# A change to a kernel

A Trainium2 kernel in raw Bass. Each change is traced through the code before it is run; then its result is given, and at the end why.

## The inputs

The reference program's inputs, by name, type and shape:

~~~text
x: float32 [32, 128, 128]
ctx_1024: float32 [32, 128, 128]
mask_1_bf0: bool [1]
mask_BxS2_fk0: float32 [32, 128]
L0_xattn_Wq: float32 [128, 128]
L0_xattn_Wk: float32 [128, 128]
L0_xattn_Wv: float32 [128, 128]
L0_xattn_Wo: float32 [128, 128]
L0_ffn_g1: float32 [128]
L0_ffn_be1: float32 [128]
L0_ffn_mix_w: float32 [128, 128]
L0_ffn_mix_b: float32 [128]
L0_ffn_g2: float32 [128]
L0_ffn_be2: float32 [128]
L0_ffn_router_w: float32 [128, 8]
L0_ffn_w1: float32 [8, 128, 512]
L0_ffn_b1: float32 [8, 512]
L0_ffn_w2: float32 [8, 512, 128]
L0_ffn_b2: float32 [8, 128]
L1_xattn_Wq: float32 [128, 128]
L1_xattn_Wk: float32 [128, 128]
L1_xattn_Wv: float32 [128, 128]
L1_xattn_Wo: float32 [128, 128]
L1_ffn_w1: float32 [512, 128]
L1_ffn_b1: float32 [512]
L1_ffn_w2: float32 [128, 512]
L1_ffn_b2: float32 [128]
L2_xattn_Wq: float32 [128, 128]
L2_xattn_bq: float32 [128]
L2_xattn_Wk: float32 [8, 128]
L2_xattn_bk: float32 [8]
L2_xattn_Wv: float32 [8, 128]
L2_xattn_bv: float32 [8]
L2_xattn_Wo: float32 [128, 128]
L2_xattn_bo: float32 [128]
L2_ffn_m1: float32 [128, 64]
L2_ffn_m2: float32 [64, 8, 64]
L2_ffn_mb: float32 [8, 64]
L2_ffn_w1: float32 [128, 8, 64]
L2_ffn_w2: float32 [64, 8, 128]
L2_ffn_b2: float32 [128]
L3_xattn_w_input: float32 [1, 128]
L3_xattn_dot_scale: float32 [128]
L3_ffn_Wg: float32 [8, 128]
L3_ffn_W1: float32 [8, 128, 512]
L3_ffn_W2: float32 [8, 256, 128]
~~~

## The kernel

This version passes the check below. Parts that the changes do not touch are left out, as marked.

~~~python
import concourse.bass as bass
from concourse import mybir
from contextlib import ExitStack
import math
F32 = mybir.dt.float32
F32R = mybir.dt.float32r
BF16 = mybir.dt.bfloat16
F16 = mybir.dt.float16
FP8 = mybir.dt.float8e4
U32 = mybir.dt.uint32
ALU = mybir.AluOpType
ACT = mybir.ActivationFunctionType
AX = mybir.AxisListType
NB = 32
S = 128
D = 128
# ... lines 17 to 22 left out
DH = D // NH
# ... lines 24 to 32 left out
        self.eng, self.sem, self.base, self.n = eng, sem, 0, 0
    def start(self, base):
        self.base, self.n = base, 0
    def did(self, ins):
        ins.then_inc(self.sem, 1)
        self.n += 1
    def wait(self):
        self.eng.wait_ge(self.sem, self.base + self.n)
    def link(self, ins):
        self.did(ins)
        self.wait()
# ... lines 44 to 50 left out
def multi_head_attention(nc, core, name, wq, wk, wv, wo, rope=False, shared_kv=None,
# ... lines 52 to 57 left out
    if rope:
        K1, K2, X, Q1, Q2, V = range(6)
        PLACE = {V: 0, K1: 1, K2: 2, X: 3, Q1: 4, Q2: 5}
    else:
        K1, X, Q1, V = range(4)
# ... lines 63 to 77 left out
    with ctx:
        def sb(what, shape, dt):
            return ctx.enter_context(nc.sbuf_tensor(f"{name}_{what}", shape, dt))
        def pb(what, dt=F32):
            return ctx.enter_context(nc.psum_tensor(f"{name}_{what}", [128, 2048 // mybir.dt.size(dt)], dt))
# ... lines 83 to 245 left out
        def values(eng, g, p):
# ... lines 247 to 253 left out
            dst = v_pad[p][:, :, :, 0:DH]
# ... lines 255 to 266 left out
        def _(pool):
# ... lines 268 to 333 left out
            else:
                first = own.n
                steps = 1 + 2 * 3
# ... lines 337 to 428 left out
        def _(dve):
# ... lines 430 to 443 left out
            def normalise(g, at, tiles=range(GB)):
                if tiles[0] == 0:
                    dve.wait_ge(rstd_done, g + 1)
                    dve.wait_ge(stats_done, g + 1)
                    if not (isinstance(g, int) and g == 0):
                        dve.wait_ge(prep_ready, U * (g - 1) + X + 1)
                for j in tiles:
                    last = dve.tensor_scalar(xn[:, j, :], core.x_tile(at * GB + j), mv[:, j, 0:1],
                                             rstd[:, j:j + 1], ALU.subtract, ALU.mult)
                if tiles[-1] == GB - 1:
                    last.then_inc(xn_done, 1)
            def rotate(g, use, dst, parts, split, written, copies, lead):
                first = use in (K1, Q1)
                table, into = (core.rope_cos, dst) if first else (core.rope_sin, rot_f)
# ... lines 458 to 588 left out
        def _(pe):
# ... lines 590 to 601 left out
            def scoresT(b, n, c):
# ... lines 603 to 606 left out
                for a in range(HQ):
                    h = c * HQ + a
                    dst = st_bank[c % 2][:, a * S:(a + 1) * S]
# ... lines 610 to 725 left out
    def __init__(self, core, sb, sem, own, per_group=1):
        self.core, self.own, self.per = core, own, per_group
# ... lines 728 to 753 left out
def names(nc, ctx, name):
    def sb(what, shape, dt=F32):
        return ctx.enter_context(nc.sbuf_tensor(f"{name}_{what}", shape, dt))
    def pb(what, dt=F32):
        return ctx.enter_context(nc.psum_tensor(f"{name}_{what}", [128, 2048 // mybir.dt.size(dt)], dt))
# ... lines 759 to 765 left out
class QuantisedFront:
    FC = 4
    def __init__(self, core, sb, sem, banks, w1T, b1, wq, bq):
        self.core, self.w1T, self.b1, self.wq, self.bq = core, w1T, b1, wq, bq
        self.h_bank, self.t_bank, self.y_bank = banks
# ... lines 771 to 777 left out
        self.h_ready = sem("front_h_ready")
# ... lines 779 to 786 left out
        own = Steps(pool, self.pool_own)
# ... lines 788 to 790 left out
    def dve(self, dve, hook):
        core, own_d = self.core, self.own_d
        own_d.eng = dve
        dve.sem_inc(self.x_added, START)
# ... lines 795 to 813 left out
    def act(self, act, hook):
        FC = self.FC
        def copy_xT(g):
            act.wait_ge(self.t_ready, g + 1)
            if g >= 2:
                act.wait_ge(self.h_ready, START + FC * (g - 1))
            act.copy(self.xnT[g % 2][:, :], self.t_bank[:, :]).then_inc(self.t_copied, 1)
        copy_xT(0)
        for g in range(NG):
            hook(g, 0)
            for f in range(FC):
                act.wait_ge(self.h_ready, START + FC * g + f + 1)
# ... lines 826 to 832 left out
    def pe(self, pe, hook):
        FC = self.FC
# ... lines 835 to 841 left out
        for started in (self.h_ready, self.y_ready):
            pe.sem_inc(started, START)
        turn(0)
        pe.sem_inc(self.h_done, 2)
        for g in range(NG):
            pe.wait_ge(self.t_copied, g + 1)
            for f in range(FC):
                pe.wait_ge(self.h_done, FC * g + f + 1)
                pe.matmul(self.h_bank[f % 2][:, :], self.w1T[:, f * 128:(f + 1) * 128], self.xnT[g % 2][:, :],
                          start=True, stop=True).then_inc(self.h_ready, 1)
# ... lines 852 to 854 left out
            pe.wait_ge(self.h_done, FC * (g + 1) + 2)
# ... lines 856 to 864 left out
def chosen_unit_ffn(nc, core, name, m1, m2b, w1, w2, b2, to_clear):
    FC, BL, W = 4, 8, 64
# ... lines 867 to 869 left out
    with ctx:
        sb, pb, sem = names(nc, ctx, name)
# ... lines 872 to 884 left out
        t_bank, o_bank, k_bank, y_bank = pb("t_bank"), pb("o_bank"), pb("k_bank"), pb("y_bank")
# ... lines 886 to 934 left out
        def _(dve):
            own_d.eng = dve
            dve.sem_inc(h_done, START)
# ... lines 938 to 940 left out
            def normalise(g, at):
                if not first(g):
                    dve.wait_ge(t_ready, g)
                norm.apply(dve, g, [core.x_tile(at * GB + j) for j in range(GB)],
                           [xn[:, j, :] for j in range(GB)]).then_inc(xn_done, 1)
            def mark(b, q):
# ... lines 947 to 949 left out
                dve.tensor_reduce(top[q][:, :], blocks(l_bank[q]), AX.X, ALU.max).then_inc(top_red, 1)
                dve.wait_ge(top_red, b + 1)
                dve.tensor_tensor(blocks(tops[q]), blocks(l_bank[q]), top[q][:, :, None].to_broadcast([S, BL, W]),
                                  ALU.is_equal).then_inc(tops_done, 1)
# ... lines 954 to 959 left out
            def add_x(b):
                dve.wait_ge(y_ready, CREDIT + b)
                dve.tensor_tensor(core.x_tile(b - 1), core.x_tile(b - 1), y_bank[:, 0:D], ALU.add).then_inc(x_added, 1)
# ... lines 963 to 982 left out
        def _(act):
# ... lines 984 to 993 left out
            def copy_tops(b):
# ... lines 995 to 997 left out
                act.copy(topsT[:, :], o_bank16[:, 0:FC * S]).then_inc(oT_copied, 1)
# ... lines 999 to 1017 left out
        def _(pe):
# ... lines 1019 to 1064 left out
            pe.sem_inc(oT_ready, START)
            pe.sem_inc(y_ready, CREDIT)
# ... lines 1067 to 1086 left out
class OneHeadFront:
    def __init__(self, core, sb, sem, banks, w_in, dot_scale):
        self.core, self.w_in, self.dot_scale = core, w_in, dot_scale
        self.t_bank, self.a_bank, self.p_bank, self.y_bank = banks
# ... lines 1091 to 1121 left out
        core = self.core
# ... lines 1123 to 1145 left out
    def dve(self, dve, hook):
        core, own_d, norm = self.core, self.own_d, self.norm
        own_d.eng = dve
        dve.sem_inc(self.x_added, START)
        tiles = lambda g: [core.x_tile(g * GB + j) for j in range(GB)]
        def normalise(g):
            if g >= 1:
                dve.wait_ge(self.t_ready, g)
            norm.apply(dve, g, tiles(g), [self.xn[:, j, :] for j in range(GB)]).then_inc(self.xn_done, 1)
# ... lines 1155 to 1189 left out
    def act(self, act, hook):
# ... lines 1191 to 1206 left out
        act.sem_inc(self.exp_done, GB)
        act.sem_inc(self.p_copied, START)
# ... lines 1209 to 1220 left out
    def pe(self, pe, hook):
# ... lines 1222 to 1228 left out
        def logits(g):
# ... lines 1230 to 1234 left out
            for j in range(GB):
                dst = self.a_bank[:, j * S:(j + 1) * S]
# ... lines 1237 to 1256 left out
        for started in (self.p_ready, self.y_ready):
            pe.sem_inc(started, START)
# ... lines 1259 to 1269 left out
def routed_ffn(nc, core, name, w1, w1_loaded, w2_dram, b1, router_w, norms, mix_w, mix_b_dram, b2_dram, slots_in, slots_out, late):
    NE, FC = 8, w2_dram.shape[2]
    PARTS = [(0, 2), (2, 4)]
    RT = 8
    NR = NB // RT
    CT = RT * S
    REGION = CT
    UT = 256
    unit_counts = [2 * (last - first) * CT // UT + NE - 1 for first, last in PARTS]
    first_units = [sum(unit_counts[:p]) for p in range(len(PARTS) + 1)]
    NU = max(unit_counts)
# ... lines 1281 to 1287 stand in the diff
    FORWARD = 5
    RING = 16
    HB = 3
# ... lines 1291 to 1295 left out
    with ctx:
        sb, pb, sem = names(nc, ctx, name)
        w2 = sb("w2", [128, NE * FC * D])
# ... lines 1299 to 1328 left out
        base = sb("base", [S, NR + 1, NE])
        begins = sb("begins", [S, len(PARTS), NE])
# ... lines 1331 to 1333 left out
        terms = sb("terms", [S, len(PARTS), 3, NE])
        weighed = sb("weighed", [S, 3, 2 * RT, NE])
        chosen = sb("chosen", [S, 3, 2, RT])
        index = sb("index", [S, 2, NB], U32)
        yg, gates, index_out = late.rows, late.gates, late.index
        MOST = CT * max(last - first for first, last in PARTS) // UT
        steps = sb("steps", [S, MOST])
        upto = sb("upto", [S, NE, NE])
        held = sb("held", [S, NE])
        lim = sb("lim", [S, NE])
        square = sb("square", [S, NE, MOST])
        units = sb("units", [S, NE])
        ends = sb("ends", [S, NE])
        passed = sb("passed", [S, NU, NE])
        which = sb("which", [S, NU])
        begun = sb("begun", [S, NU])
        row = sb("row", [S, NU])
        expert_of = sb("expert_of", [S, last_unit], U32)
# ... lines 1352 to 1358 stand in the diff
        y_bank = pb("y_bank")
        x_bank = pb("x_bank")
        t_bank = [pb(f"t_bank{i}") for i in range(2)]
# ... lines 1362 to 1385 left out
        table_done = sem("table_done")
# ... lines 1387 to 1391 left out
        w1_copied = sem("w1_copied")
        h_ready = sem("h_ready")
        a_done = sem("a_done")
        y_ready = sem("y_ready")
        y_copied = sem("y_copied")
        y_stored = [sem(f"y_stored{i}") for i in range(BUF)]
        gathered = [sem(f"gathered{i}") for i in range(RING)]
        x_added = sem("x_added")
        mix_done = sem("mix_done")
        mix_b_loaded = sem("mix_b_loaded")
        z_added = sem("z_added")
# ... lines 1403 to 1408 stand in the diff
            def load(u):
                p = part_of_unit[u]
                if u == first_units[p]:
                    sp.wait_ge(table_done, p + 1)
# ... lines 1413 to 1415 left out
                at = sp.value_load(row_of[0:1, u:u + 1], min_val=0, max_val=slots_in.shape[0] - UT)
                sp.dma_start(xe[u % XBUF][:, :, :], slots_in[bass.ds(at, UT), :].rearrange("(p j) d -> p j d", j=2))\
                    .then_inc(x_loaded[u % XBUF], 16)
            def store(u):
                p = part_of_unit[u]
                sp.wait_ge(y_copied, u + 1)
                at = (u - first_units[p]) * UT
                sp.dma_start(slots_out[p][at:at + UT, :].rearrange("(p j) d -> p j d", j=2), ye[u % BUF][:, :, :])\
                    .then_inc(y_stored[u % BUF], 16)
# ... lines 1425 to 1427 left out
            for p, (first, last) in enumerate(PARTS):
                region = slots_in[first * NE * REGION:last * NE * REGION, :].rearrange("(e n) d -> e n d", e=NE)
                sp.dma_start(region[:, 0:UT, :].rearrange("e (p j) d -> p e (j d)", j=2),
# ... lines 1431 to 1439 left out
            for i in range(BUF):
                sp.wait_ge(y_stored[i], 16 * len(range(i, last_unit, BUF)))
        @block.gpsimd
        def _(pool):
# ... lines 1444 to 1460 left out
            def scatter(c, begin, end):
                if begin == 0:
                    pool.wait_ge(index_done, c + 1)
                for i in range(begin, end):
                    before = 2 * RT * (c - PARTS[part_of_chunk[c]][0]) + i
                    if c >= 2 and before and i % 4 == 0:
                        pool.wait_ge(scattered[part_of_chunk[c]], 16 * before)
                    b, k = c * RT + i // 2, i % 2
                    pool.indirect_dma_start(
                        out=slots_in[:, :], out_offset=bass.IndirectOffsetOnAxis(index[:, k, b:b + 1], 0),
                        in_=r[:, b, :], in_offset=None).then_inc(scattered[part_of_chunk[c]], 16)
            def gather(p):
                pool.wait_ge(out_rows_done, p + 1)
                for i in range(BUF):
                    pool.wait_ge(y_stored[i], 16 * len(range(i, first_units[p + 1], BUF)))
                for b in range(PARTS[p][0] * RT, PARTS[p][1] * RT):
                    pool.wait_ge(y_copied, first_units[p + 1] + b - PARTS[p][0] * RT)
                    if b >= RING:
                        pool.wait_ge(x_added, b - RING + 1)
                    for k in range(2):
                        pool.indirect_dma_start(
                            out=yg[:, b % RING, k, :], out_offset=None, in_=slots_out[p][:, :],
                            in_offset=bass.IndirectOffsetOnAxis(index_out[:, k, b:b + 1], 0))\
# ... lines 1484 to 1489 left out
            scatter(0, 0, 8)
            inverse_deviation(1)
            scatter(0, 8, 2 * RT)
            scale_of_z(2)
            scatter(1, 0, 10)
# ... lines 1495 to 1503 stand in the diff
        def _(dve):
            own = Steps(dve, dve_own)
            over_e = lambda v: v[:, :, None].to_broadcast([S, RT, NE])
# ... lines 1507 to 1513 left out
            def scale(g):
                dve.wait_ge(scale_done, g // 2 + 1)
                for b in range(g * GB, (g + 1) * GB):
                    last = dve.tensor_scalar(z[:, b % RT, :], core.x_tile(b), mv_x[:, b, 0:1],
                                             scale_z[g // 2 % 2][:, b % RT:b % RT + 1], ALU.subtract, ALU.mult)
                last.then_inc(z_done, 1)
            def mix(g):
# ... lines 1521 to 1530 left out
                dve.sem_inc(z_added, 1)
# ... lines 1532 to 1539 left out
            def add_x1(g):
                own.did(dve.tensor_tensor(core.x_group(g), core.x_group(g),
                                          x1[:, half(g), :].rearrange("t b d -> t (b d)"), ALU.add))
            def normalise(g):
                dve.wait_ge(rstd_done, g // 2 + 1)
                for b in range(g * GB, (g + 1) * GB):
                    last = dve.tensor_scalar(r[:, b, :], x1[:, b % RT, :], mv_1[:, b % RT, 0:1],
                                             rstd_1[:, b % RT:b % RT + 1], ALU.subtract, ALU.mult)
                last.then_inc(r_done, 1)
            def below_max(c):
# ... lines 1550 to 1552 left out
                dve.tensor_tensor(lg[:, :, :], logits, over_e(lmax[:, :]), ALU.subtract).then_inc(l_done, 1)
# ... lines 1554 to 1561 left out
            def choose_first(c):
                dve.wait_ge(e_done, c + 1)
                own.link(dve.tensor_reduce(psum_[:, :], pr[:, :, :], AX.X, ALU.add))
# ... lines 1565 to 1573 left out
            def locate(c):
# ... lines 1575 to 1577 left out
                before = begins[:, p, :] if c == PARTS[p][0] else base[:, c, :]
                own.did(dve.tensor_tensor(place[:, :, :], earlier[:, 0:RT, :],
                                          before[:, None, :].to_broadcast([S, RT, NE]), ALU.add))
                own.link(dve.tensor_tensor(base[:, c + 1, :], before, earlier[:, RT, :], ALU.add))
                own.link(dve.tensor_tensor(placed[:, :, :, :], pick[:, :, chunk(c), :],
# ... lines 1583 to 1624 stand in the diff
                                              pick[:, k:k + 1, chunk(c), :].to_broadcast([S, 3, RT, NE]),
                                              terms[:, part_of_chunk[c], :, None, :].to_broadcast([S, 3, RT, NE]), ALU.mult))
                own.wait()
                own.link(dve.tensor_reduce(chosen[:, :, :, :].rearrange("t c k b -> t c (k b)"), weighed[:, :, :, :],
                                           AX.X, ALU.add))
                own.did(dve.tensor_tensor(chosen[:, 0, :, :], chosen[:, 0, :, :], slot[:, :, chunk(c)], ALU.add))
                own.link(dve.tensor_tensor(chosen[:, 1, :, :], slot[:, :, chunk(c)], chosen[:, 1, :, :], ALU.is_ge))
                own.link(dve.tensor_tensor(chosen[:, 2, :, :], chosen[:, 1, :, :], chosen[:, 2, :, :], ALU.mult))
                own.link(dve.tensor_tensor(index_out[:, :, chunk(c)], chosen[:, 0, :, :], chosen[:, 2, :, :], ALU.add))
                if c + 1 == PARTS[part_of_chunk[c]][1]:
                    dve.sem_inc(out_rows_done, 1)
# ... lines 1636 to 1650 stand in the diff
                dve.wait_ge(gathered[b % RING], 32 * (b // RING + 1))
                own.link(dve.scalar_tensor_tensor(core.x_tile(b), yg[:, b % RING, 0, :], gates[:, 0, b:b + 1],
                                                  core.x_tile(b), ALU.mult, ALU.add))
                dve.scalar_tensor_tensor(core.x_tile(b), yg[:, b % RING, 1, :], gates[:, 1, b:b + 1],
# ... lines 1655 to 1660 left out
            own.did(dve.tensor_scalar(iota_less[:, :], core.iota8[:, :], -float(NE), None, ALU.add))
            for p, (first, last) in enumerate(PARTS):
                own.did(dve.tensor_scalar(begins[:, p, :], core.iota8[:, :], float((last - first) * REGION),
                                          float(first * NE * REGION), ALU.mult, ALU.add))
            own.did(dve.tensor_scalar(steps[:, :], core.iota_units[:, 0:MOST], float(UT), None, ALU.mult))
            own.did(dve.tensor_tensor(upto[:, :, :], core.iota8[:, None, :].to_broadcast([S, NE, NE]),
                                      core.iota8[:, :, None].to_broadcast([S, NE, NE]), ALU.is_le))
# ... lines 1668 to 1675 left out
            dve.sem_inc(mix_done, 1)
            scale(0)
            scale(1)
            for c in range(HEAD):
# ... lines 1680 to 1682 left out
                add_x1(2 * c)
                add_x1(2 * c + 1)
                statistics(2 * c + 2)
                normalise(2 * c)
                normalise(2 * c + 1)
# ... lines 1688 to 1693 left out
                if c + 1 < HEAD:
                    scale(2 * c + 3)
                locate(c)
# ... lines 1697 to 1707 stand in the diff
                    if since == 0:
                        scale(2 * c)
                        scale(2 * c + 1)
# ... lines 1711 to 1738 stand in the diff
                            add_result(b)
        @block.scalar
        def _(act):
# ... lines 1742 to 1756 left out
            def copy_x(u):
                act.wait_ge(u_ready, u + 1)
                if u >= 3:
                    act.wait_ge(h_ready, 2 * (u - 2))
                act.activation(xT[u % 3][:, :], x_bank[:, 0:UT], ACT.Identity, scale=g2[:, 0:1], bias=be2[:, 0:1])\
                    .then_inc(x_copied, 1)
            def activate(u):
                act.wait_ge(table_done, part_of_unit[u] + 1)
                e = act.value_load(expert_of[0:1, u:u + 1], min_val=0, max_val=NE - 1)
                for q in range(2):
                    act.wait_ge(h_ready, 2 * u + q + 1)
# ... lines 1768 to 1786 left out
            for u in range(last_unit):
                if u + 1 < last_unit:
                    activate(u + 1)
                if u + 3 < last_unit:
                    copy_x(u + 3)
                for c in BEGIN:
                    since = u - BEGIN[c]
# ... lines 1794 to 1803 stand in the diff
            def turn_z(g):
                pe.wait_ge(z_done, g + 1)
                if g >= 2:
# ... lines 1807 to 1854 left out
            def hidden(u):
                pe.wait_ge(x_copied, u + 1)
                pe.wait_ge(w1_copied, u + 1)
                for q in range(2):
                    if 2 * u + q >= HB:
# ... lines 1860 to 1877 stand in the diff
            turn_z(1)
            mix(0)
            mix(1)
# ... lines 1881 to 1897 left out
            for u in range(last_unit):
                if u + 1 < last_unit:
                    hidden(u + 1)
                if u + 3 < last_unit:
                    turn_slots(u + 3)
                for c in BEGIN:
                    since = u - BEGIN[c]
                    if since == 1:
                        turn_z(2 * c)
# ... lines 1907 to 1916 stand in the diff
                        count(c)
                result(u)
    end_stage(nc, sem.all)
def capacity_ffn(nc, core, name, w1, w1_loaded, w2_dram, router_w, capacity, slots_in, slots_out, out, front):
    NE, FC = 8, w2_dram.shape[2]
    PARTS = CAPACITY_PARTS
    RT = 8
    NR = NB // RT
    CT = RT * S
    UT = 256
    unit_counts = [2 * (last - first) * CT // UT + NE - 1 for first, last in PARTS]
    first_units = [sum(unit_counts[:p]) for p in range(len(PARTS) + 1)]
    NU = max(unit_counts)
    last_unit = first_units[-1]
    MOST = CT * max(last - first for first, last in PARTS) // UT
    ADDS = {0: 21, 1: 40}
    BUF = 4
# ... lines 1934 to 1942 left out
    with ctx:
        sb, pb, sem = names(nc, ctx, name)
# ... lines 1945 to 1956 left out
        base = sb("base", [S, NR + 1, NE])
        begins = sb("begins", [S, len(PARTS), NE])
# ... lines 1959 to 1964 left out
        index = sb("index", [S, 2, NB], U32)
# ... lines 1966 to 1969 left out
        terms = sb("terms", [S, len(PARTS), 3, NE])
        weighed = sb("weighed", [S, 3, 2 * RT, NE])
        chosen = sb("chosen", [S, 3, 2, RT])
        steps = sb("steps", [S, MOST])
        upto = sb("upto", [S, NE, NE])
        kept = sb("kept", [S, 2, NE])
        held = sb("held", [S, NE])
        lim = sb("lim", [S, NE])
        square = sb("square", [S, NE, MOST])
        units = sb("units", [S, NE])
        ends = sb("ends", [S, NE])
        passed = sb("passed", [S, NU, NE])
        which = sb("which", [S, NU])
        begun = sb("begun", [S, NU])
        row = sb("row", [S, NU])
        expert_of = sb("expert_of", [S, last_unit], U32)
        row_of = sb("row_of", [S, last_unit], U32)
        xe = [sb(f"xe{i}", [S, 2, D]) for i in range(XBUF)]
        xT = [sb(f"xT{i}", [D, UT]) for i in range(3)]
        w1_u = [sb(f"w1_u{i}", [D, 2 * FC * 128]) for i in range(2)]
        act_h = [sb(f"act_h{i}", [128, FC * UT]) for i in range(2)]
        h = [sb(f"h{i}", [128, FC, UT]) for i in range(2)]
        ye = [sb(f"ye{i}", [S, 2, D]) for i in range(BUF)]
# ... lines 1993 to 1996 left out
        y_bank = pb("y_bank")
# ... lines 1998 to 2002 left out
        layer = front(sb, sem, (r_bank, h_bank[1], v_bank[1], y_bank))
# ... lines 2004 to 2015 left out
        table_done = sem("table_done")
# ... lines 2017 to 2021 left out
        w1_copied = sem("w1_copied")
# ... lines 2023 to 2027 left out
        y_copied = sem("y_copied")
        y_stored = [sem(f"y_stored{i}") for i in range(BUF)]
# ... lines 2030 to 2040 left out
        def _(sp):
            def load(u):
                p = part_of_unit[u]
                if u == first_units[p]:
                    sp.wait_ge(table_done, p + 1)
# ... lines 2046 to 2051 left out
            def store(u):
                p = part_of_unit[u]
                sp.wait_ge(y_copied, u + 1)
                at = (u - first_units[p]) * UT
                sp.dma_start(slots_out[p][at:at + UT, :].rearrange("(p j) d -> p j d", j=2), ye[u % BUF][:, :, :])\
                    .then_inc(y_stored[u % BUF], 16)
# ... lines 2058 to 2079 left out
        def _(pool):
# ... lines 2081 to 2107 left out
            for p, (first, last) in enumerate(PARTS):
                pool.wait_ge(out_rows_done, p + 1)
                for i in range(BUF):
                    pool.wait_ge(y_stored[i], 16 * len(range(i, first_units[p + 1], BUF)))
# ... lines 2112 to 2122 left out
        def _(dve):
# ... lines 2124 to 2134 left out
            def normalise(c):
                dve.wait_ge(rstd_done, c + 1)
                for b in range(c * RT, (c + 1) * RT):
                    last = dve.tensor_scalar(xn[:, b, :], core.x_tile(b), mv[:, b, 0:1], rstd[:, b:b + 1],
                                             ALU.subtract, ALU.mult)
                    if b % GB == GB - 1:
                        last.then_inc(xn_done, 1)
            def choose(c):
# ... lines 2143 to 2159 left out
                dve.tensor_tensor(diff[c % 2][:, :], top[:, 1, :], top[:, 0, :], ALU.subtract).then_inc(diff_done, 1)
            def locate(c):
                p = part_of_chunk[c]
                region = begins[:, p, :] if c == PARTS[p][0] else begun_at[:, c, :]
                dve.wait_ge(p_ready, c + 1 if c < 2 else NR)
# ... lines 2165 to 2187 left out
            def table(p):
                first, last = PARTS[p]
                n, at = unit_counts[p], first_units[p]
                per_u = lambda v: v[:, None, :].to_broadcast([S, n, NE])
                per_e = lambda v: v[:, :, None].to_broadcast([S, n, NE])
                numbers = core.iota_units[:, 0:n]
                hit = passed[:, 0:n, :]
                for i, c in enumerate((first, last)):
                    own.did(dve.tensor_scalar(kept[:, i, :], base[:, c, :], float(capacity), None, ALU.min))
                own.wait()
                own.link(dve.tensor_tensor(held[:, :], kept[:, 1, :], kept[:, 0, :], ALU.subtract))
                own.did(dve.tensor_scalar(lim[:, :], held[:, :], -float(UT), 0.0, ALU.add, ALU.max))
                own.link(dve.tensor_tensor(square[:, :, :], held[:, :, None].to_broadcast([S, NE, MOST]),
                                           steps[:, None, :].to_broadcast([S, NE, MOST]), ALU.is_gt))
                own.link(dve.tensor_reduce(units[:, :], square[:, :, :], AX.X, ALU.add))
                own.link(dve.tensor_tensor(square[:, :, 0:NE], upto[:, :, :],
                                           units[:, None, :].to_broadcast([S, NE, NE]), ALU.mult))
                own.link(dve.tensor_reduce(ends[:, :], square[:, :, 0:NE], AX.X, ALU.add))
                own.link(dve.tensor_tensor(hit, per_u(ends[:, :]), per_e(numbers), ALU.is_le))
                own.link(dve.tensor_reduce(which[:, 0:n], hit[:, :, 0:NE - 1], AX.X, ALU.add))
                own.link(dve.tensor_tensor(hit, hit, per_u(ends[:, :]), ALU.mult))
                own.link(dve.tensor_reduce(begun[:, 0:n], hit[:, :, 0:NE - 1], AX.X, ALU.max))
                own.did(dve.tensor_copy(expert_of[:, at:at + n], which[:, 0:n]))
                own.did(dve.tensor_tensor(begun[:, 0:n], numbers, begun[:, 0:n], ALU.subtract))
                own.link(dve.tensor_tensor(hit, per_u(core.iota8[:, :]), per_e(which[:, 0:n]), ALU.is_equal))
                own.link(dve.tensor_tensor(hit, hit, per_u(lim[:, :]), ALU.mult))
                own.link(dve.tensor_reduce(row[:, 0:n], hit, AX.X, ALU.add))
                own.did(dve.tensor_scalar(which[:, 0:n], which[:, 0:n], float((last - first) * CT),
                                          float(first * NE * CT), ALU.mult, ALU.add))
                own.link(dve.scalar_tensor_tensor(row[:, 0:n], begun[:, 0:n], float(UT), row[:, 0:n], ALU.mult, ALU.min))
                own.link(dve.tensor_tensor(row[:, 0:n], row[:, 0:n], which[:, 0:n], ALU.add))
                own.link(dve.tensor_copy(row_of[:, at:at + n], row[:, 0:n]))
                own.did(dve.scalar_tensor_tensor(terms[:, p, 2, :], units[:, :], float(UT), lim[:, :], ALU.mult, ALU.subtract))
                own.did(dve.tensor_tensor(terms[:, p, 1, :], lim[:, :], begins[:, p, :], ALU.add))
                own.link(dve.tensor_tensor(terms[:, p, 0, :], ends[:, :], units[:, :], ALU.subtract))
                own.did(dve.tensor_scalar(terms[:, p, 2, :], terms[:, p, 2, :], -float(UT), None, ALU.add))
                own.link(dve.scalar_tensor_tensor(terms[:, p, 0, :], terms[:, p, 0, :], float(UT), begins[:, p, :],
                                                  ALU.mult, ALU.subtract))
                dve.sem_inc(table_done, 1)
            def out_rows(c):
                p = part_of_chunk[c]
                for k in range(2):
                    own.did(dve.tensor_tensor(weighed[:, :, k * RT:(k + 1) * RT, :],
                                              pick[:, k:k + 1, chunk(c), :].to_broadcast([S, 3, RT, NE]),
                                              terms[:, p, :, None, :].to_broadcast([S, 3, RT, NE]), ALU.mult))
                own.wait()
                own.link(dve.tensor_reduce(chosen[:, :, :, :].rearrange("t c k b -> t c (k b)"), weighed[:, :, :, :],
                                           AX.X, ALU.add))
                own.did(dve.tensor_tensor(chosen[:, 0, :, :], chosen[:, 0, :, :], slot[:, :, chunk(c)], ALU.add))
                own.link(dve.tensor_tensor(chosen[:, 1, :, :], slot[:, :, chunk(c)], chosen[:, 1, :, :], ALU.is_ge))
                own.link(dve.tensor_tensor(chosen[:, 2, :, :], chosen[:, 1, :, :], chosen[:, 2, :, :], ALU.mult))
                own.link(dve.tensor_tensor(chosen[:, 0, :, :], chosen[:, 0, :, :], chosen[:, 2, :, :], ALU.add))
                own.link(dve.tensor_scalar(index_out[:, :, chunk(c)], chosen[:, 0, :, :], float(unit_counts[p] * UT - 1), 0.0,
                                           ALU.min, ALU.max))
                if c + 1 == PARTS[p][1]:
                    dve.sem_inc(out_rows_done, 1)
            def copy_w1(u):
                dve.wait_ge(table_done, part_of_unit[u] + 1)
                e = dve.value_load(expert_of[0:1, u:u + 1], min_val=0, max_val=NE - 1)
                if u >= 2:
                    dve.wait_ge(v_ready, u - 1)
                dve.tensor_copy(w1_u[u % 2][:, :], w1[:, bass.ds(e * (2 * FC * 128), 2 * FC * 128)]).then_inc(w1_copied, 1)
# ... lines 2250 to 2320 left out
        def _(act):
# ... lines 2322 to 2339 left out
            def copy_x(u):
# ... lines 2341 to 2343 left out
                act.copy(xT[u % 3][:, :], t_bank[u % 2][:, 0:UT]).then_inc(x_copied, 1)
# ... lines 2345 to 2349 left out
            def copy_y(u):
                act.wait_ge(y_ready, u + 1)
                if u >= BUF:
                    act.wait_ge(y_stored[u % BUF], 16 * (u // BUF))
                act.copy(ye[u % BUF][:, :, :].rearrange("p j d -> p (j d)"), y_bank[:, 0:2 * D])\
                    .then_inc(y_copied, 1)
# ... lines 2356 to 2367 left out
        def _(pe):
# ... lines 2369 to 2383 left out
            def count(c):
                pe.wait_ge(c_done, c + 1 if c < 2 else NR)
# ... lines 2386 to 2428 left out
            def hidden(u):
                p = u % 2
                pe.wait_ge(x_copied, u + 1)
                pe.wait_ge(w1_copied, u + 1)
# ... lines 2433 to 2468 left out
def program(nc, ap, out, stages=range(8)):
    core = Core()
    ctx = ExitStack()
    with ctx:
        def sb(what, shape, dt=F32):
            return ctx.enter_context(nc.sbuf_tensor(what, shape, dt))
# ... lines 2475 to 2478 left out
        core.x_tile = lambda b: x_sb[:, bass.ds((b + 1) * D, D)]
        core.wrapped = lambda g: g % NG
        core.x_group = lambda g: x_sb[:, bass.ds(g * GT + D, GT)]
        settled = ctx.enter_context(nc.semaphore("settled"))
        core.settle = lambda eng: eng.sem_inc(settled, 1)
        core.ctxT_dram, core.ctx_dram, core.mask_dram = ap["ctxT"], ap["ctx"], ap["mask"]
        core.q_scratch = [dram(f"q_scratch{i}", (2, 5, D, HALF), BF16) for i in range(2)]
        core.k_scratch = {n: [dram(f"k_scratch{n}_{i}", (2, 3, n, HALF), BF16) for i in range(2)] for n in (D, DH)}
# ... lines 2487 to 2491 left out
        core.ident = sb("ident", [128, 128])
        core.ident16 = sb("ident16", [128, 128], BF16)
        core.pick_head = sb("pick_head", [96, NH, S], BF16)
        core.pick_dram = dram("pick_rows", (S - COMBO, NH * HALF), BF16)
        core.rope_cos = sb("rope_cos", [D, S])
        core.rope_sin = sb("rope_sin", [D, S])
        core.minus_half = sb("minus_half", [128, 2 * GB])
        core.ones_row = sb("ones_row", [1, S])
        core.iota8 = sb("iota8", [S, 8])
        core.iota_units = sb("iota_units", [S, 64])
        core.earlier = sb("earlier", [S, S], BF16)
        wide_earlier = sb("wide_earlier", [S, S])
        core.ones16 = sb("ones16", [S, S], BF16)
        core.first_tie = sb("first_tie", [128, 128], BF16)
# ... lines 2506 to 2565 left out
        with nc.sbuf_tensor("narrow_pick", [S - COMBO, NH], F32) as narrow_pick,\
                nc.sbuf_tensor("wide_pick_head", [96, NH, S], F32) as wide_pick_head,\
                nc.sbuf_tensor("wide_pick", [S - COMBO, NH, HALF], BF16) as wide_pick, nc.Block() as block:
# ... lines 2569 to 2616 left out
        late.first, late.results = 16, routed_out[-1]
        late.rows, late.gates, late.index = (late_ctx.enter_context(nc.sbuf_tensor(f"late_{what}", shape, dt)) for what, shape, dt in (
# ... lines 2619 to 2664 left out
def laid_out(i):
# ... lines 2666 to 2685 left out
    row = lambda v: np.asarray(v).reshape(1, -1)
# ... lines 2687 to 2722 left out
~~~

## The check

Each version is built for the chip and then run in the instruction-level simulator with its race detector on. The run must end, and the outputs must be finite and agree with the reference within bounds. A version can fail by a data race, a semaphore race, a deadlock, NaN or inf, wrong values, a read of memory that it has not written, or a refusal by the build. The simulator fills memory that was never written with NaN and refuses most reads of bytes that still belong to an earlier tile.

## Change 1, to the kernel above

~~~diff
--- before.py
+++ after.py
@@ -1281,7 +1281,8 @@
     last_unit = first_units[-1]
     HEAD = 3
     BEGIN = {3: 0}
-    LAG = 9
+    LAG = 10
+    WBUF = 3
     ADDS = {0: 25}
     BUF = 4
     XBUF = 6
@@ -1352,7 +1353,7 @@
         row_of = sb("row_of", [S, last_unit], U32)
         xe = [sb(f"xe{i}", [S, 2, D]) for i in range(XBUF)]
         xT = [sb(f"xT{i}", [D, UT]) for i in range(3)]
-        w1_u = [sb(f"w1_u{i}", [D, FC * 128]) for i in range(2)]
+        w1_u = [sb(f"w1_u{i}", [D, FC * 128]) for i in range(WBUF)]
         h = [sb(f"h{i}", [128, FC, UT]) for i in range(2)]
         ye = [sb(f"ye{i}", [S, 2, D]) for i in range(BUF)]
         h_bank = [pb(f"h_bank{i}") for i in range(HB)]
@@ -1403,6 +1404,7 @@
         dve_own, pool_own = sem("dve_own"), sem("pool_own")
         block = ctx.enter_context(nc.Block())
         chunk = lambda c: slice(c * RT, (c + 1) * RT)
+        y_half = lambda u: y_bank[:, u % 2 * 2 * D:(u % 2 + 1) * 2 * D]
         half = lambda g: slice(g % 2 * GB, (g % 2 + 1) * GB)
         @block.sync
         def _(sp):
@@ -1495,9 +1497,9 @@
             inverse_deviation(2)
             scatter(1, 10, 2 * RT)
             scale_of_z(3)
-            scatter(2, 0, 8)
+            scatter(2, 0, 12)
             inverse_deviation(3)
-            scatter(2, 8, 2 * RT)
+            scatter(2, 12, 2 * RT)
             scatter(3, 0, 2 * RT)
             gather(0)
         @block.vector
@@ -1583,42 +1585,45 @@
                                            place[:, None, :, :].to_broadcast([S, 2, RT, NE]), ALU.mult))
                 own.link(dve.tensor_reduce(slot[:, :, chunk(c)], placed[:, :, :, :], AX.X, ALU.add))
                 dve.tensor_copy(index[:, :, chunk(c)], slot[:, :, chunk(c)]).then_inc(index_done, 1)
-            def table(p):
+            def table(p, pieces=(0, 1, 2)):
                 first, last = PARTS[p]
                 n, at = unit_counts[p], first_units[p]
                 per_u = lambda v: v[:, None, :].to_broadcast([S, n, NE])
                 per_e = lambda v: v[:, :, None].to_broadcast([S, n, NE])
                 numbers = core.iota_units[:, 0:n]
                 hit = passed[:, 0:n, :]
-                own.link(dve.tensor_tensor(held[:, :], base[:, last, :], begins[:, p, :], ALU.subtract))
-                own.did(dve.tensor_scalar(lim[:, :], held[:, :], -float(UT), 0.0, ALU.add, ALU.max))
-                own.link(dve.tensor_tensor(square[:, :, :], held[:, :, None].to_broadcast([S, NE, MOST]),
-                                           steps[:, None, :].to_broadcast([S, NE, MOST]), ALU.is_gt))
-                own.link(dve.tensor_reduce(units[:, :], square[:, :, :], AX.X, ALU.add))
-                own.link(dve.tensor_tensor(square[:, :, 0:NE], upto[:, :, :],
-                                           units[:, None, :].to_broadcast([S, NE, NE]), ALU.mult))
-                own.link(dve.tensor_reduce(ends[:, :], square[:, :, 0:NE], AX.X, ALU.add))
-                own.link(dve.tensor_tensor(hit, per_u(ends[:, :]), per_e(numbers), ALU.is_le))
-                own.link(dve.tensor_reduce(which[:, 0:n], hit[:, :, 0:NE - 1], AX.X, ALU.add))
-                own.link(dve.tensor_tensor(hit, hit, per_u(ends[:, :]), ALU.mult))
-                own.link(dve.tensor_reduce(begun[:, 0:n], hit[:, :, 0:NE - 1], AX.X, ALU.max))
-                own.did(dve.tensor_copy(expert_of[:, at:at + n], which[:, 0:n]))
-                own.did(dve.tensor_tensor(begun[:, 0:n], numbers, begun[:, 0:n], ALU.subtract))
-                own.link(dve.tensor_tensor(hit, per_u(core.iota8[:, :]), per_e(which[:, 0:n]), ALU.is_equal))
-                own.link(dve.tensor_tensor(hit, hit, per_u(lim[:, :]), ALU.mult))
-                own.link(dve.tensor_reduce(row[:, 0:n], hit, AX.X, ALU.add))
-                own.did(dve.tensor_scalar(which[:, 0:n], which[:, 0:n], float((last - first) * REGION),
-                                          float(first * NE * REGION), ALU.mult, ALU.add))
-                own.link(dve.scalar_tensor_tensor(row[:, 0:n], begun[:, 0:n], float(UT), row[:, 0:n], ALU.mult, ALU.min))
-                own.link(dve.tensor_tensor(row[:, 0:n], row[:, 0:n], which[:, 0:n], ALU.add))
-                own.link(dve.tensor_copy(row_of[:, at:at + n], row[:, 0:n]))
-                own.did(dve.scalar_tensor_tensor(terms[:, p, 2, :], units[:, :], float(UT), lim[:, :], ALU.mult, ALU.subtract))
-                own.did(dve.tensor_tensor(terms[:, p, 1, :], lim[:, :], begins[:, p, :], ALU.add))
-                own.link(dve.tensor_tensor(terms[:, p, 0, :], ends[:, :], units[:, :], ALU.subtract))
-                own.did(dve.tensor_scalar(terms[:, p, 2, :], terms[:, p, 2, :], -float(UT), None, ALU.add))
-                own.link(dve.scalar_tensor_tensor(terms[:, p, 0, :], terms[:, p, 0, :], float(UT), begins[:, p, :],
-                                                  ALU.mult, ALU.subtract))
-                dve.sem_inc(table_done, 1)
+                if 0 in pieces:
+                    own.link(dve.tensor_tensor(held[:, :], base[:, last, :], begins[:, p, :], ALU.subtract))
+                    own.did(dve.tensor_scalar(lim[:, :], held[:, :], -float(UT), 0.0, ALU.add, ALU.max))
+                    own.link(dve.tensor_tensor(square[:, :, :], held[:, :, None].to_broadcast([S, NE, MOST]),
+                                               steps[:, None, :].to_broadcast([S, NE, MOST]), ALU.is_gt))
+                    own.link(dve.tensor_reduce(units[:, :], square[:, :, :], AX.X, ALU.add))
+                    own.link(dve.tensor_tensor(square[:, :, 0:NE], upto[:, :, :],
+                                               units[:, None, :].to_broadcast([S, NE, NE]), ALU.mult))
+                    own.link(dve.tensor_reduce(ends[:, :], square[:, :, 0:NE], AX.X, ALU.add))
+                if 1 in pieces:
+                    own.link(dve.tensor_tensor(hit, per_u(ends[:, :]), per_e(numbers), ALU.is_le))
+                    own.link(dve.tensor_reduce(which[:, 0:n], hit[:, :, 0:NE - 1], AX.X, ALU.add))
+                    own.link(dve.tensor_tensor(hit, hit, per_u(ends[:, :]), ALU.mult))
+                    own.link(dve.tensor_reduce(begun[:, 0:n], hit[:, :, 0:NE - 1], AX.X, ALU.max))
+                    own.did(dve.tensor_copy(expert_of[:, at:at + n], which[:, 0:n]))
+                    own.did(dve.tensor_tensor(begun[:, 0:n], numbers, begun[:, 0:n], ALU.subtract))
+                if 2 in pieces:
+                    own.link(dve.tensor_tensor(hit, per_u(core.iota8[:, :]), per_e(which[:, 0:n]), ALU.is_equal))
+                    own.link(dve.tensor_tensor(hit, hit, per_u(lim[:, :]), ALU.mult))
+                    own.link(dve.tensor_reduce(row[:, 0:n], hit, AX.X, ALU.add))
+                    own.did(dve.tensor_scalar(which[:, 0:n], which[:, 0:n], float((last - first) * REGION),
+                                              float(first * NE * REGION), ALU.mult, ALU.add))
+                    own.link(dve.scalar_tensor_tensor(row[:, 0:n], begun[:, 0:n], float(UT), row[:, 0:n], ALU.mult, ALU.min))
+                    own.link(dve.tensor_tensor(row[:, 0:n], row[:, 0:n], which[:, 0:n], ALU.add))
+                    own.link(dve.tensor_copy(row_of[:, at:at + n], row[:, 0:n]))
+                    own.did(dve.scalar_tensor_tensor(terms[:, p, 2, :], units[:, :], float(UT), lim[:, :], ALU.mult, ALU.subtract))
+                    own.did(dve.tensor_tensor(terms[:, p, 1, :], lim[:, :], begins[:, p, :], ALU.add))
+                    own.link(dve.tensor_tensor(terms[:, p, 0, :], ends[:, :], units[:, :], ALU.subtract))
+                    own.did(dve.tensor_scalar(terms[:, p, 2, :], terms[:, p, 2, :], -float(UT), None, ALU.add))
+                    own.link(dve.scalar_tensor_tensor(terms[:, p, 0, :], terms[:, p, 0, :], float(UT), begins[:, p, :],
+                                                      ALU.mult, ALU.subtract))
+                    dve.sem_inc(table_done, 1)
             def out_rows(c):
                 for k in range(2):
                     own.did(dve.tensor_tensor(weighed[:, :, k * RT:(k + 1) * RT, :],
@@ -1636,15 +1641,15 @@
             def copy_w1(u):
                 dve.wait_ge(table_done, part_of_unit[u] + 1)
                 e = dve.value_load(expert_of[0:1, u:u + 1], min_val=0, max_val=NE - 1)
-                if u >= 2:
-                    dve.wait_ge(h_ready, 2 * (u - 1))
-                dve.tensor_copy(w1_u[u % 2][:, :], w1[:, bass.ds(e * (FC * 128), FC * 128)]).then_inc(w1_copied, 1)
+                if u >= WBUF:
+                    dve.wait_ge(h_ready, 2 * (u - WBUF + 1))
+                dve.tensor_copy(w1_u[u % WBUF][:, :], w1[:, bass.ds(e * (FC * 128), FC * 128)]).then_inc(w1_copied, 1)
                 return e
             def copy_y(u, e):
                 dve.wait_ge(y_ready, u + 1)
                 if u >= BUF:
                     dve.wait_ge(y_stored[u % BUF], 16 * (u // BUF))
-                dve.tensor_tensor(ye[u % BUF][:, :, :], y_bank[:, 0:2 * D].rearrange("t (j d) -> t j d", j=2),
+                dve.tensor_tensor(ye[u % BUF][:, :, :], y_half(u).rearrange("t (j d) -> t j d", j=2),
                                   b2[:, bass.ds(e * D, D)][:, None, :].to_broadcast([S, 2, D]), ALU.add)\
                     .then_inc(y_copied, 1)
             def add_result(b):
@@ -1697,11 +1702,11 @@
                 if c + 1 == PARTS[0][1]:
                     table(0)
                     dve.wait_ge(w1_loaded, 16 * NE)
-                    expert = {0: copy_w1(0), 1: copy_w1(1)}
+                    expert = {u: copy_w1(u) for u in range(WBUF)}
             dve.wait_ge(b2_loaded, 16)
             for u in range(last_unit):
-                if u + 2 < last_unit:
-                    expert[u + 2] = copy_w1(u + 2)
+                if u + WBUF < last_unit:
+                    expert[u + WBUF] = copy_w1(u + WBUF)
                 copy_y(u, expert[u])
                 for c in BEGIN:
                     since = u - BEGIN[c]
@@ -1711,28 +1716,22 @@
                     if since in (2, 3):
                         mix(2 * c + since - 2)
                         statistics_1(2 * c + since - 2)
-                    if since == 4:
-                        add_x1(2 * c)
-                        normalise(2 * c)
-                        add_x1(2 * c + 1)
-                        normalise(2 * c + 1)
-                    if since == 6:
+                    if since in (4, 5):
+                        add_x1(2 * c + since - 4)
+                        normalise(2 * c + since - 4)
+                    if since == 7:
                         below_max(c)
-                    if since == 7:
+                    if since == 8:
                         choose_first(c)
-                    if since == 8:
+                    if since == 9:
                         choose_second(c)
                     if since == LAG:
                         locate(c)
-                if u == BEGIN[NR - 1] + LAG + 1:
-                    table(1)
-                    out_rows(0)
-                if u == BEGIN[NR - 1] + LAG + 2:
-                    out_rows(1)
-                if u == BEGIN[NR - 1] + LAG + 12:
-                    out_rows(2)
-                if u == BEGIN[NR - 1] + LAG + 13:
-                    out_rows(3)
+                located = u - BEGIN[NR - 1] - LAG
+                if located in (1, 2, 3):
+                    table(1, (located - 1,))
+                if located in (4, 5, 10, 11):
+                    out_rows((4, 5, 10, 11).index(located))
                 for p in range(len(PARTS) - 1):
                     for b in range(PARTS[p][0] * RT, PARTS[p][1] * RT):
                         if u == ADDS[p] + b - PARTS[p][0] * RT:
@@ -1794,10 +1793,10 @@
                     if since == 1:
                         copy_n(2 * c)
                         copy_n(2 * c + 1)
-                    if since == 5:
+                    if since == 6:
                         copy_r(2 * c)
                         copy_r(2 * c + 1)
-                    if since == 6:
+                    if since == 7:
                         exponent(c)
         @block.tensor
         def _(pe):
@@ -1860,18 +1859,18 @@
                         pe.wait_ge(a_done, 2 * u + q - HB + 1)
                     for f in range(2 * q, 2 * q + 2):
                         dst = h_bank[(2 * u + q) % HB][:, f % 2 * UT:(f % 2 + 1) * UT]
-                        last = pe.matmul(dst, w1_u[u % 2][:, f * 128:(f + 1) * 128], xT[u % 3][:, :],
+                        last = pe.matmul(dst, w1_u[u % WBUF][:, f * 128:(f + 1) * 128], xT[u % 3][:, :],
                                          start=True, stop=True)
                     last.then_inc(h_ready, 1)
             def result(u):
                 pe.wait_ge(table_done, part_of_unit[u] + 1)
                 e = pe.value_load(expert_of[0:1, u:u + 1], min_val=0, max_val=NE - 1)
                 pe.wait_ge(a_done, 2 * u + 2)
-                if u >= 1:
-                    pe.wait_ge(y_copied, u)
+                if u >= 2:
+                    pe.wait_ge(y_copied, u - 1)
                 for j in range(2):
                     for f in range(FC):
-                        last = pe.matmul(y_bank[:, j * D:(j + 1) * D], h[u % 2][:, f, j * S:(j + 1) * S],
+                        last = pe.matmul(y_half(u)[:, j * D:(j + 1) * D], h[u % 2][:, f, j * S:(j + 1) * S],
                                          w2[:, bass.ds(e * (FC * D) + f * D, D)], start=(f == 0), stop=(f == FC - 1))
                 last.then_inc(y_ready, 1)
             turn_z(0)
@@ -1907,10 +1906,10 @@
                         turn_z(2 * c + 1)
                     if since in (2, 3):
                         mix(2 * c + since - 2)
-                    if since == 5:
+                    if since == 6:
                         turn_r(2 * c)
                         turn_r(2 * c + 1)
-                    if since == 6:
+                    if since == 7:
                         logits(2 * c)
                         logits(2 * c + 1)
                     if since == LAG:
~~~

### Trace

1. Diff in order.
   - Constants: `LAG` 9→10, `WBUF = 3`.
   - `w1_u` has three buffers instead of two.
   - `y_half(u)` picks fp32 columns `u % 2 * 2 * D` to `(u % 2 + 1) * 2 * D` of `y_bank`.
   - Pool queue: `scatter(2, ...)` splits at 12 instead of 8.
   - `table` is cut into pieces 0, 1, 2.
   - `copy_w1` uses `u % WBUF` and waits on `h_ready` accordingly. `copy_y` reads `y_half(u)`.
   - DVE: three first copies, look-ahead of `WBUF`; `add_x1`/`normalise` at since 4 and 5; `below_max`, `choose_first`, `choose_second` at 7, 8, 9; table pieces and `out_rows` by `located`.
   - ACT: `copy_r` at 6, `exponent` at 7.
   - PE: `hidden` reads `w1_u[u % WBUF]`; `result` waits `y_copied >= u - 1` and writes `y_half(u)`; `turn_r` at 6, `logits` at 7.

2. `w1_u` slots. Are bytes overwritten while PE still reads them? Units 0, 1, 2 fill slots 0, 1, 2 with no wait. At u=0 DVE runs `copy_w1(3)` into slot 0 behind `h_ready >= 2`, both halves of `hidden(0)`. At u=20, `copy_w1(23)` uses slot 2 and waits for 42, so `hidden(20)` is finished; its slot is also 2. The last, `copy_w1(45)` at u=42, uses slot 0 and waits for 86, which is `hidden(42)`, slot 0. PE's `w1_copied >= u + 1` covers the read, and `u % WBUF` matches on both sides. The `expert` dictionary still has an entry for each u before `copy_y(u, expert[u])`. The extra buffer is FC*512 bytes per partition; no total can be formed.

3. `copy_w1` timing. `hidden(u)` is issued in PE iteration u-1, and DVE iteration u needs only that. No circular wait arises from it.

4. `table(1)` in pieces. `BEGIN[3]` is 0 and `LAG` is 10, so pieces run at u=11, 12, 13. Could a partial result be unfinished or overwritten between them? `lim` is issued with `own.did`, but the following `own.link` on `square` waits for the whole count, `lim` included. Piece 1 ends with two `own.did` instructions, on `expert_of` and `begun`. Piece 2's first instruction reads `which`, complete since its link, and writes `hit`, whose last reader was linked. That link then drains both pending instructions before `which` and `begun` are used further. `copy_y`, `copy_w1` and the absent `add_result` (first at u=25) touch none of these arrays. `table_done` rises only in piece 2. `table(0)` uses the default and runs all three.

5. Is `table_done >= 2` early enough? Unit counts are 2*2*1024/256 + 7 = 23 per part, so part 1 begins at unit 23. DVE first asks for it in `copy_w1(23)` at u=20, after u=13. PE and ACT ask at or later than about the same iteration. The sync engine's loop is left out, so its exact load position cannot be checked.

6. `out_rows` at located 4, 5, 10, 11 gives u=14, 15, 20, 21 for chunks 0 to 3. Chunks 2 and 3 use `terms[:, 1]`, complete at 13. `out_rows_done` first rises at 15; `gather(0)` needs 23 units stored anyway, and `add_result(0)` is at 25.

7. The late router chain. DVE `normalise(6)` at 4 and `normalise(7)` at 5 precede PE's `turn_r` at 6 and ACT's `copy_r` at 6. `logits` at 7 is issued before `result(7)`, and DVE's `below_max` follows `copy_y(7)`. ACT's `exponent` at 7 follows `activate(8)` and `copy_x(10)`, so `result(7)`, which needs `activate(7)`, is not blocked. `choose_first` at 8, `choose_second` at 9, PE's count at 10 and `locate` at 10 keep the former spacing, one trip later. The split of `add_x1` and `normalise` leaves x1 halves distinct: `half(6)` and `half(7)`.

8. Pool order. `scatter(2, 0, 12)` waits for `index_done >= 3`, given in the HEAD loop, and for earlier scatter counts at i=4 and 8. `inverse_deviation(3)` comes four scatters later, but those scatters need nothing from the later DVE work. No cycle follows.

9. `y_bank` columns. D is 128, so `y_half(0)` is columns 0 to 255, bytes 0 to 1023, and `y_half(1)` is columns 256 to 511, bytes 1024 to 2047. `pb` makes a tensor of 2048 bytes per partition: exactly one bank. Both halves therefore lie in the same bank, over all 128 partitions.

10. Accumulation bits. Does `start=(f == 0)` in one half damage the other? It clears the bits of the whole bank, but only one group is open at a time: j=0 finishes before j=1, and `result(u-1)` precedes `result(u)` on PE. Bits are cleared, not data, so values of the other half stay.

11. Can PE write one half while DVE reads the other? `result(1)` has no `y_copied` wait at all, since the guard is `if u >= 2`. It waits for `a_done >= 4` and the table. `copy_y(0)` becomes ready at `y_ready >= 1`, once `result(0)` completes. So after `result(0)`, DVE reads columns 0 to 255 while PE may write 256 to 511. A middle trip, u=30: `result(30)` waits for `y_copied >= 29`, meaning `copy_y(28)` finished; `copy_y(29)` waits for `y_ready >= 30`, satisfied by `result(29)`. Nothing here puts `copy_y(29)` before `result(30)`. The last pair, `copy_y(44)` and `result(45)`, is the same.

12. Does another wait order them indirectly? Before `result(30)`, PE runs `hidden(31)`, which needs `w1_copied >= 32`. DVE issued `copy_w1(31)` in iteration 28, before `copy_y(28)`. That is no barrier against `copy_y(29)`. The `a_done` path goes from `hidden(30)` through ACT's `activate(30)`, whose printed waits are the table and `h_ready`. In the old version `y_copied >= u` ordered exactly this pair, and that wait is the one weakened.

13. Is disjoint bytes enough? The Trainium skill's PSUM page says no: a TensorE write and a VectorE read in one bank and quadrant collide even on disjoint columns, the hardware does not arbitrate, and semaphores should guard by bank. Other double buffering printed here uses separate banks, such as `t_bank[u % 2][:, 0:UT]` in `capacity_ffn`.

14. Weighing. Buffers, table pieces and the shifted schedule hold on the printed lines. The one uncovered pair is PE's `result(u)` against DVE's `copy_y(u-1)` in the single bank `y_bank`, available from u=1 onward on most trips. The bytes differ, so a purely byte-wise detector would miss it and the values would then be right; but the check counts a bank conflict as a race. The forecast is a data race through a PSUM bank conflict.

Verdict before the run: it fails with a data race (chance of passing: 35 in 100).

### Result

The version failed with a data race.

~~~text
PsumBankConflict: PSUM bank conflict (core 0): PE WRITE(E0_y_bank) and the earlier DVE READ(E0_y_bank) both use PSUM bank 3, partitions 0-31, and nothing orders them: the earlier instruction is DVE instruction #749 and engine PE is only synchronized with DVE instructions through #747.
Prior Instruction I-5364 : DVE TensorTensor out=[dt.float32@E0_ye1_set:[[256, 128], [1, 256]]] in=[dt.float32@E0_y_bank_set+256:[[512, 128], [1, 256]], dt.float32@E0_b2_set:R[DVE_tmp_5369][[1024, 128], [0, 2], [1, 128]]] op=AluOpType.add  update:S[E0_y_copied]++1
Current Instruction I-9184 :  PE Matmult out=[dt.float32@E0_y_bank_set:[[512, 128], [1, 128]]] in=[dt.float32@E0_w2_set:R[PE_tmp_9182][[4096, 128], [1, 128]], dt.float32@E0_h0_set:[[1024, 128], [1, 128]]] start_tensor_calc=True stop_tensor_calc=False tile_size=(128, 128) tile_position=(0, 0) 
~~~

## Trying a fix

Step 11 of the trace found this fault. The PE WRITE is a `result` matmul into columns 0 to 127 of `y_bank`. DVE instruction #749 is the preceding `copy_y`, reading the half at +256 into `ye1`. PE knows DVE only through #747. The weakened `y_copied` wait must again cover `copy_y(u - 1)`.

~~~diff
--- before.py
+++ after.py
@@ -1867,6 +1867,6 @@
                 e = pe.value_load(expert_of[0:1, u:u + 1], min_val=0, max_val=NE - 1)
                 pe.wait_ge(a_done, 2 * u + 2)
-                if u >= 2:
-                    pe.wait_ge(y_copied, u - 1)
+                if u >= 1:
+                    pe.wait_ge(y_copied, u)
                 for j in range(2):
                     for f in range(FC):
~~~

With `y_copied >= u`, `result(u)` starts after `copy_y(u - 1)` has finished, so PE and DVE no longer share bank 3 unordered. `copy_y(u - 1)` needs only `y_ready >= u`, earlier `h_ready` counts and older stores, so no circular wait appears. No space is added. The halves, the three weight buffers and the shifted schedule stay. A second fault in the shifted stages or left-out lines could still surface, but the printed waits look sound. Chance of passing: 83 in 100.

The patched version passed the check.

The run confirms that `y_copied >= u` orders every checked pair and that no deadlock follows; the patched version was not run on a chip. The patch cures the fault and gives up the overlap of `result(u)` with `copy_y(u - 1)`, so the halves of `y_half` no longer serve it. Two banks would keep it, if one is free. "needs only" is false: DVE's queue before that copy also holds waits such as `rstd_done`.

## Why change 1 failed

The rule, from the message and the Trainium skill's PSUM page, is that two engines in one bank and quadrant must be ordered, whatever the columns. Before the change, `pe.wait_ge(y_copied, u)` ordered each write after the previous copy.

A chip can be harmed: the skill page measured `PSUM_COLLISION` and wrong reads for overlapping TensorE writes and VectorE accesses. Whether this pair overlaps there was not tested.

The trace in hindsight. The forecast was right; steps 9, 12 and 13 decided it, with the pair that step 11 traces at u=30.

Steps 11 and 14 start too early: "available from u=1 onward". Before `result(1)`, PE runs `turn_z(6)`, whose `z_done >= 7` comes from `scale(6)`, issued after `copy_y(0)`. On the printed lines the first open pair is `result(2)` with `copy_y(1)`, which fits `ye1` and `h0` in the message; the body of PE's `mix`, which runs before `result(2)`, is left out.

Step 3, "DVE iteration u needs only that": `copy_y(u)` also needs `y_ready >= u + 1`, from `result(u)`.

Step 4, "touch none of these arrays": `copy_w1` loads `expert_of`, though columns 14 to 16 at u=11 to 13, while piece 1 writes from 23.

Step 2, "with no wait": `table_done` is awaited.

The result settles step 14's doubt about byte-wise detection.

To carry over. When a change double-buffers a PSUM tile by columns and loosens the wait on its reader, check whether both halves share one bank and what still orders TensorE's next write after the other engine's read. Include orderings borrowed from unrelated semaphores when finding the first open trip.
